# A change to a kernel

A Trainium2 kernel in raw Bass. Each change is traced through the code before it is run; then its result is given, and at the end why.

## The inputs

From the reference program:

~~~python
kernel_name = 'mk_seq_postln_d1_jaxref_r8_41e9c8'
~~~

The reference program's inputs, by name, type and shape:

~~~text
L0_attn_x: float32 [1, 2048, 128]
L0_attn_Wq: float32 [128, 128]
L0_attn_Wk: float32 [128, 128]
L0_attn_Wv: float32 [128, 128]
L0_ffn_wqkv: float32 [2, 128, 1536]
L0_ffn_q_scale: float32 [2, 64]
L0_ffn_k_scale: float32 [2, 64]
L0_ffn_wo: float32 [2, 512, 128]
L0_ffn_ln_g: float32 [2, 128]
L0_ffn_ln_b: float32 [2, 128]
L0_ffn_w1: float32 [2, 128, 682]
L0_ffn_b1: float32 [2, 682]
L0_ffn_w2: float32 [2, 341, 128]
L0_ffn_b2: float32 [2, 128]
~~~

## The kernel

This version passes the check below. Parts that the changes do not touch are left out, as marked.

~~~python
import concourse.bass as bass
from concourse import mybir
from contextlib import ExitStack
import numpy as np
P = 128
N = 2048
TILES = N // P
D = 128
DEPTH = 2
HEADS = 8
DH = 64
PAIRS = HEADS // 2
WINDOW = 64
INNER = HEADS * DH
HID = int(D * 4 * 2 / 3)
CHUNKS = [(c, min(P, HID - c)) for c in range(0, HID, P)]
GROUP = 512
GROUPS = N // GROUP
AHEAD = 5
NEG = -3.0e38
EPS = 1e-5
NORM_BANK = (1, 2, 3, 7)
NORM_PARTS = (slice(0, 14), slice(14, 16))
HALVES = ((0, 64), (64, 128))
def build(nc, x, w_qkv1, rope1, w_qkv, q_scale, k_scale, w_o, ln_g, ln_b, w_1, b_1, w_2, b_2, xpos, out):
# ... lines 26 to 32 left out
    with ctx:
        def sb(name, shape, dt=F):
            return ctx.enter_context(nc.sbuf_tensor(name, shape, dt))
        def sem(name):
            return ctx.enter_context(nc.semaphore(name))
        ident = sb("ident", [P, P])
# ... lines 39 to 51 left out
        b1 = sb("b1", [P, DEPTH, 2, len(CHUNKS)])
# ... lines 53 to 55 left out
        x0 = sb("x0", [P, N + 1])
        xa = sb("xa", [P, N + 1])
        xb = sb("xb", [P, N + 1])
        flat = scaled[:].rearrange("p a s t d -> p (a s t d)")
        x_tok = flat[:, 0:N].rearrange("p (t d) -> p t d", d=D)
# ... lines 61 to 64 left out
        rope = arena[:, 0:2 * N].rearrange("p (a n) -> p a n", a=2)
        xt, qt, kt = (arena[:, N * a:N * (a + 1)] for a in (2, 3, 4))
        v1 = arena[:, 5 * N:6 * N].rearrange("p (t d) -> p t d", d=D)
        vx = arena[0:1, 6 * N:7 * N].rearrange("p (t d) -> p t d", d=D)
        rope_tmp = arena[:, 7 * N:7 * N + 2 * GROUP].rearrange("p (a n) -> p a n", a=2)
        stats = sb("stats", [P, TILES, 6])
        mean_var = sb("mean_var", [P, TILES, 2])
        std = sb("std", [P, TILES])
        rstd = sb("rstd", [P, TILES])
        nmax = sb("nmax", [P, 2])
        bias = sb("bias", [P, 2])
# ... lines 76 to 84 left out
        pbuf = big[:, 0:2 * N].rearrange("p (u n) -> p u n", u=2)
        ptb = big[:, 2 * N:2 * N + 1024].rearrange("p (b n) -> p b n", b=2)
        ptx = big[:, 2 * N + 1024:2 * N + 1152]
# ... lines 88 to 99 left out
        eps = sb("eps", [P, 1])
        hc, rs, hn, sqf = (arena[:, N * a:N * (a + 1)] for a in range(4))
        ge, gu = big[:, 0:len(CHUNKS) * GROUP], big[:, N:N + len(CHUNKS) * GROUP]
        hn_hi, hn_lo, gu_hi, gu_lo = (nc.alloc_sbuf_tensor_at(f"{n}", [P, N], R, offset=arena_at + 4 * N * (4 + a))
                                      for a, n in enumerate(("hn_hi", "hn_lo", "gu_hi", "gu_lo")))
        fin = arena[:, 0:N]
        y_out = arena[:, N:2 * N].rearrange("p (t d) -> p t d", d=D)
        ps = ctx.enter_context(nc.psum_tensor("ps", [P, 8, 512], F))
# ... lines 108 to 114 stand in the diff
        s_vx = [sem(f"v1_rows_moved_{j}") for j in range(GROUPS)]
        s_s1, s_m1, s_b1, s_e1 = sem("scores1"), sem("max1"), sem("bias1"), sem("exp1")
        s_t1, s_pv1, s_ri1, s_o1 = sem("p1_transposed"), sem("out1"), sem("rinv1"), sem("res1")
        s_te1 = {"scalar": sem("pt1_saved_by_scalar"), "vector": sem("pt1_saved_by_vector")}
        s_bs, s_ba, s_sd, s_rd, s_ln1 = sem("bn_stats"), sem("bn_aggr"), sem("std_made"), sem("rstd_made"), sem("normed")
        s_ve, s_eps = sem("var_eps"), sem("eps_made")
        s_x0p, s_x0, s_xac = sem("x0_in_psum"), sem("x0_saved"), sem("xa_copied")
        s_hs, s_hl, s_proj, s_sq, s_qs, s_vsv, s_ks, s_ss = [sem(n) for n in (
            "hs_high_staged", "hs_low_staged", "qkv_in_psum", "squared", "q_saved", "v_saved", "k_saved", "sumsq_made")]
        s_nm, s_nq, s_nr = sem("norm_clipped"), sem("norm_rooted"), sem("norm_inverted")
        s_qn, s_tc, s_ts, s_qr = sem("qk_normed"), sem("times_cos"), sem("times_sin"), sem("qk_rotated")
        s_tt, s_kev, s_qev = sem("qk_transposed"), sem("kt_saved"), sem("qt_saved")
        s_s, s_mx, s_exp, s_inv, s_pn = [sem(n) for n in (
            "scores", "score_max", "score_exp", "exp_inv", "probs")]
        s_pt, s_pte, s_pv, s_oe, s_y, s_xb = [sem(n) for n in (
            "probs_transposed", "pt_saved", "pv_in_psum", "ot_saved", "attn_y", "xb_made")]
        s_vout = [sem("v_written_0"), sem("v_written_1")]
        s_vst = [sem("v_staged_0"), sem("v_staged_1")]
        s_cp, s_hc, s_sqf, s_vp2, s_ln, s_rs, s_hr, s_hn = [sem(n) for n in (
            "centred_in_psum", "centred_saved", "centred_squared", "var_in_psum", "var_log", "rstd_row", "hn_scaled", "hn_made")]
        s_g, s_a, s_ge, s_gu, s_y2, s_xf = [sem(n) for n in (
# ... lines 136 to 142 stand in the diff
        def tiles_in_pairs(eng, first, loop_from, loop_to, last, step):
            for t in range(first, loop_from):
                step(t, t % 2)
            with eng.Fori(loop_from // 2, loop_to // 2) as pair:
                for u in range(2):
# ... lines 148 to 153 left out
        def keys1(i):
            return min(P * (i + 1) + 1, N)
# ... lines 156 to 158 left out
        for i in range(TILES):
            lots = [list(range(k, min(k + 4, i + 1))) for k in range(0, i + 1, 4)]
            lots += [None] * (keys1(i) > P * (i + 1))
            for n, keys in enumerate(lots):
# ... lines 163 to 172 left out
        def save1(eng, copy, lot):
            _, keys, who, _ = LOTS[lot]
            eng.wait_ge(s_t1, lot + 1)
            after(eng, s_pv1, lot - 1)
            if keys is None:
                ins = copy(ptx[0:1, :], ps[0:1, 4 + lot % 2, 0:P])
            else:
                m = P * len(keys)
                ins = copy(ptb[:, lot % 2, 0:m], ps[:, 4 + lot % 2, 0:m])
            ins.then_inc(s_te1[who], 1)
# ... lines 183 to 185 left out
        def _(sp):
            for j in range(GROUPS):
                sp.dma_start(x_tok[:, 4 * j:4 * j + 4, :], x.rearrange("b (t p) d -> p (b t) d", p=P)[:, 4 * j:4 * j + 4, :]).then_inc(s_x[j], 16)
                if j == 0:
                    sp.dma_start(w1st[:], w_qkv1.rearrange("a p e -> p a e")).then_inc(s_w1st, 16)
            for j in range(GROUPS):
                part = slice(GROUP * j, GROUP * (j + 1))
                sp.dma_start(rope[:, :, part], rope1.rearrange("a p n -> p a n")[:, :, part]).then_inc(s_rope[j], 16)
# ... lines 194 to 197 left out
            for l in range(DEPTH):
# ... lines 199 to 205 left out
                for j, v in enumerate((ln_g, ln_b, b_2)):
# ... lines 207 to 214 left out
            sp.wait_ge(s_x0p, GROUPS)
            load_tables()
            for l in range(DEPTH):
# ... lines 218 to 223 left out
                def stage(t, u):
                    T = TILES * l + t
                    after(sp, s_pv, T - 1)
# ... lines 227 to 230 left out
                if l + 1 < DEPTH:
# ... lines 232 to 234 left out
                if l + 1 < DEPTH:
                    sp.wait_ge(s_qr, TILES * (l + 1))
                    load_tables()
            for j in range(GROUPS):
                sp.wait_ge(s_fo, 4 * (j + 1))
                sp.dma_start(out.rearrange("b (t p) d -> p (b t) d", p=P)[:, 4 * j:4 * j + 4, :],
                             y_out[:, 4 * j:4 * j + 4, :]).then_inc(s_out, 16)
            sp.wait_ge(s_out, 16 * GROUPS)
        @block.gpsimd
        def _(pool):
            g = nc.gpsimd
            steps = [0]
            def chain(ins):
                steps[0] += 1
                ins.then_inc(s_cchain, 1)
                pool.wait_ge(s_cchain, steps[0])
            chain(g.memset(ident[:], 0.0))
# ... lines 252 to 257 stand in the diff
            chain(g.memset(average[:], 1.0 / D))
            chain(g.tensor_scalar(centre[:], ident[:], -1.0 / D, None, ALU.add))
            for m in (mask2, mask2_first):
                chain(g.memset(m[:], 0.0))
                for a, b in HALVES:
                    for w in range(2):
                        for half in range(2):
                            own = half == w
                            v = m[a:b, :, w, half, :]
                            chain(g.affine_select(out=v, in_=v, compare_op=ALU.is_ge, fill=NEG, base=0,
                                                  pattern=[[0, 2], [-1 if own else 1, WINDOW]],
                                                  channel_multiplier=1 if own else -1))
# ... lines 270 to 278 stand in the diff
                splits[0] += 1
                pool.wait_ge(s_wsplit, splits[0])
                g.tensor_tensor(lo, w, hi.bitcast(F), ALU.subtract).then_inc(semaphore, 1)
            def split_wqkv(l):
                pool.wait_ge(s_wqkv, 16 * (l + 1))
                after(pool, s_proj, 3 * TILES * l)
                split(wqkv_hi[:], wqkv_lo[:], wqkv[:], s_wq)
            def split_w12(l):
                pool.wait_ge(s_wrest, 16 * 28)
                after(pool, s_y2, GROUPS * l)
                split(w1_hi[:], w1_lo[:], w1[:, l], s_w12)
                for c, (o, m) in enumerate(CHUNKS):
# ... lines 291 to 294 left out
            for l in range(DEPTH):
                src = xa if l else x0
                if l:
                    pool.wait_ge(s_xf, 2 * GROUPS * l)
                else:
                    pool.wait_ge(s_x0, 2 * GROUPS)
                def stage_h(t, u):
                    T = TILES * l + t
                    after(pool, s_proj, 3 * (T - 1))
                    g.tensor_copy(hs_hi[:, u, :], src[:, bass.ds(P * t, P)]).then_inc(s_hs, 1)
                tiles_in_pairs(pool, 0, 2, TILES, TILES, stage_h)
                def scale_tables(t):
                    row = bass.ds(t, 1)
                    cos, sin = (scaled[:, c, :, row, :].rearrange("p s o d -> p s (o d)") for c in range(2))
                    g.tensor_tensor(cos, cos, qkscale[:, l], ALU.mult).then_inc(s_scaled, 1)
                    for h in range(2):
                        o, i = slice(32 * h, 32 * h + 32), slice(32 * (1 - h), 32 * (1 - h) + 32)
                        g.tensor_tensor(sin[:, :, o], sin[:, :, o], qkscale[:, l, :, i], ALU.mult).then_inc(s_scaled, 1)
# ... lines 313 to 317 left out
                def front(t, T):
                    pool.wait_ge(s_scaled, 3 * T + 3)
                    pool.wait_ge(s_qn, T + 1)
                    after(pool, s_tt, 2 * T)
                    g.tensor_tensor(tc.rearrange("p (s h) d -> p s h d", s=2), qn.rearrange("p (s h) d -> p s h d", s=2),
                                    scaled[:, 0, :, bass.ds(t, 1), :].to_broadcast([P, 2, HEADS, DH]),
                                    ALU.mult).then_inc(s_tc, 1)
                def step(t, u):
# ... lines 326 to 328 left out
                    if not (isinstance(t, int) and t < 0):
                        pool.wait_ge(s_inv, T + 1)
                        after(pool, s_pt, 2 * T)
                        g.tensor_tensor(pr.rearrange("p (b k) -> p b k", b=8), sc[u].rearrange("p (b k) -> p b k", b=8),
                                        sinv[:, :, None].to_broadcast([P, 8, P]), ALU.mult).then_inc(s_pn, 1)
# ... lines 334 to 336 left out
                if l + 1 < DEPTH:
                    split_wqkv(l + 1)
                for j in range(GROUPS):
                    part = slice(GROUP * j, GROUP * (j + 1))
# ... lines 341 to 347 stand in the diff
                    part = slice(GROUP * j + h, GROUP * (j + 1) + h)
                    g.tensor_tensor(fin[a:b, GROUP * j:GROUP * (j + 1)], xa[a:b, part], x0[a:b, part],
                                    ALU.add).then_inc(s_fs, 1)
# ... lines 351 to 357 stand in the diff
                if t % 4 == 3:
                    ins.then_inc(s_xtp, 1)
            pe.wait_ge(s_w1st, 16)
            def project1(j):
                pe.wait_ge(s_xt, j + 1)
                after(pe, s_v, j)
# ... lines 364 to 368 left out
                for s in range(2):
                    after(pe, s_rsn, 2 * j + s - 1)
                    for r in range(2):
                        ins = mm(ps[:, 4 + 2 * s + r, :], w1st[:, 2 * s + r, :], xt[:, GROUP * j:GROUP * (j + 1)],
                                 start=True, stop=True)
                    ins.then_inc(s_qkp, 1)
                pe.wait_ge(s_rsn, 2 * j + 1)
                for a in range(4):
                    t = 4 * j + a
# ... lines 378 to 383 stand in the diff
                d, e = P * i, min(P * (i + 1), n)
                masked = (d // 512, (n - 1) // 512)
                for c in range(0, n, 512):
                    m = min(512, n - c)
                    mm(ps[:, c // 512, 0:m], qt[:, P * i:P * (i + 1)], kt[:, c:c + m], start=True,
                       stop=c // 512 not in masked, skip_group_check=True)
                ins = mm(ps[:, d // 512, d % 512:d % 512 + P], ident_bf[:], mask1[:, 0:P], start=False, stop=True, skip_group_check=True)
                if n > e:
                    ins = mm(ps[:, e // 512, e % 512:e % 512 + 1], ident_bf[:], mask1[:, P:P + 1], start=False, stop=True, skip_group_check=True)
                ins.then_inc(s_s1, 1)
            def transpose1(lot):
# ... lines 395 to 397 left out
                if keys is None:
                    ins = tr(ps[0:1, bank, 0:P], pbuf[:, i % 2, P * (i + 1):P * (i + 1) + 1], ident[:])
                else:
                    for a, k in enumerate(keys):
                        ins = tr(ps[:, bank, P * a:P * (a + 1)], pbuf[:, i % 2, P * k:P * (k + 1)], ident[:])
                ins.then_inc(s_t1, 1)
            def product1(lot):
                i, keys, _, _ = LOTS[lot]
                await_saved1(pe, lot)
                if keys is None:
                    pe.wait_ge(s_vx[(i + 1) // 4], 16)
                    ins = mm(ps[:, 6 + i % 2, 0:P], ptx[0:1, :], vx[0:1, i + 1, :], start=False, stop=True)
                else:
                    for a, k in enumerate(keys):
                        ins = mm(ps[:, 6 + i % 2, 0:P], ptb[:, lot % 2, P * a:P * (a + 1)], v1[:, k, :],
                                 start=k == 0, stop=lot == ends1[i] - 1 and a == len(keys) - 1)
                ins.then_inc(s_pv1, 1)
            def output1(i):
# ... lines 416 to 423 left out
                after(pe, s_o1, i - 1)
# ... lines 425 to 439 left out
            for t in range(TILES):
                pe.wait_ge(s_ln1, t + 1)
                ins = tr(ps[:, t // 4, P * (t % 4):P * (t % 4 + 1)], x_tok[:, t, :], ident[:])
                if t % 4 == 3:
                    ins.then_inc(s_x0p, 1)
            for l in range(DEPTH):
                pe.wait_ge(s_wq, l + 1)
                if l == 0:
                    pe.wait_ge(s_x0, 2 * GROUPS)
                def project(t, u):
# ... lines 450 to 454 left out
                    for a in range(3):
                        part = slice(INNER * a, INNER * (a + 1))
                        mm(ps[:, 3 * u + a, :], hs_hi[:, u, :], wqkv_hi[:, part], start=True, stop=False)
                        mm(ps[:, 3 * u + a, :], hs_hi[:, u, :], wqkv_lo[:, part], start=False, stop=False)
                        mm(ps[:, 3 * u + a, :], hs_lo[:, u, :], wqkv_hi[:, part], start=False, stop=True).then_inc(s_proj, 1)
# ... lines 460 to 462 left out
                def transposes(t, T, u):
# ... lines 464 to 466 left out
                    for s, bank in ((1, 0), (0, 1)):
                        for g in range(PAIRS):
                            c = INNER * s + P * g
                            ins = tr(ps[:, bank, P * g:P * (g + 1)], qr[:, c:c + P], ident[:])
                        ins.then_inc(s_tt, 1)
                def scores(t, T, u):
# ... lines 473 to 478 left out
                    for b in range(2):
# ... lines 480 to 485 left out
                        for g in (2 * b, 2 * b + 1):
                            for w, keys in enumerate((even, odd)):
                                c = 256 * (g % 2) + P * w
                                ins = mm(ps[:, 2 + b, c:c + P], qbd[:, g, w].rearrange("p h q -> p (h q)"), keys[:, g],
                                         start=False, stop=True, skip_group_check=True)
                        ins.then_inc(s_s, 1)
                def transpose_probs(t, T):
                    pe.wait_ge(s_pn, T + 1)
                    for b in range(2):
                        for a in range(4):
                            c = 512 * b + P * a
                            ins = tr(ps[:, 4 + b, P * a:P * (a + 1)], pr[:, c:c + P], ident[:])
                        ins.then_inc(s_pt, 1)
                def values(t, T, u):
                    pe.wait_ge(s_vst[u], staged(l, t, u))
                    after(pe, s_oe, 2 * T)
                    for b in range(2):
                        pe.wait_ge(s_pte, 2 * T + b + 1)
                        for a in range(4):
                            g, w = 2 * b + a // 2, a % 2
                            c = 512 * b + P * a
                            ins = mm(ps[:, 6 + b, P * a:P * (a + 1)], (vs if w else vm)[:, u, P * g:P * (g + 1)], pt2[:, c:c + P],
                                     start=True, stop=True)
                    ins.then_inc(s_pv, 1)
                def project_out(t, T, kept):
                    pe.wait_ge(s_kev, kept)
                    pe.wait_ge(s_oe, 2 * T + 2)
                    for g in range(PAIRS):
                        ins = mm(ps[:, 0, 0:P], wo[:, l, g, :], ot[:, g, :], start=g == 0, stop=g == PAIRS - 1)
                    ins.then_inc(s_y, 1)
                def centred(j):
                    pe.wait_ge(s_xb, 2 * (TILES * l + 4 * j + 4))
                    mm(ps[:, NORM_BANK[j], :], centre[:], xb[:, GROUP * j:GROUP * (j + 1)], start=True, stop=True).then_inc(s_cp, 1)
                def variance(j):
                    pe.wait_ge(s_sqf, GROUPS * l + j + 1)
                    mm(ps[:, NORM_BANK[j], :], average[:], sqf[:, GROUP * j:GROUP * (j + 1)], start=True, stop=True).then_inc(s_vp2, 1)
                def step(t, u):
                    T = TILES * l + t
                    exact = isinstance(t, int)
                    ahead = not (exact and t + 1 >= TILES)
                    if not (exact and not 0 <= t < TILES):
                        scores(t, T, u)
                    if not (exact and t < 2):
                        values(t - 2, T - 2, u)
                    if ahead:
                        transposes(t + 1, T + 1, 1 - u)
# ... lines 532 to 553 stand in the diff
                    return mm(o, w[1], x[0], start=False, stop=stop)
                def up(j, J):
                    part = slice(GROUP * j, GROUP * (j + 1))
                    h = (hn_hi[:, part], hn_lo[:, part])
                    pe.wait_ge(s_nlo, J + 1)
                    for c, (o, m) in enumerate(CHUNKS):
                        after(pe, s_gu, 3 * (J - 1) + c + 1)
                        for bank, f, semaphore in ((2 * c, HID + o, s_g), (2 * c + 1, o, s_a)):
                            one_pass(ps[0:m, bank, :], (w1_hi[:, f:f + m], w1_lo[:, f:f + m]), h, True, True).then_inc(semaphore, 1)
                def down(j, J):
                    after(pe, s_xf, 2 * J)
                    for c, (o, m) in enumerate(CHUNKS):
                        part = slice(GROUP * c, GROUP * (c + 1))
                        pe.wait_ge(s_glo, 3 * J + c + 1)
                        ins = one_pass(ps[:, 6, :], (w2_hi[0:m, c, :], w2_lo[0:m, c, :]), (gu_hi[0:m, part], gu_lo[0:m, part]),
# ... lines 569 to 584 stand in the diff
            for j in range(GROUPS):
                act.wait_ge(s_xtp, j + 1)
                act_fn(xt[:, GROUP * j:GROUP * (j + 1)], ps[:, j, :], ACT.Copy).then_inc(s_xt, 1)
            def save_v1(j):
                act.wait_ge(s_vp, j + 1)
                act_fn(v1[:, 4 * j:4 * j + 4, :].rearrange("p t d -> p (t d)"), ps[:, 4, :], ACT.Copy).then_inc(s_v, 1)
            for j in range(2):
                save_v1(j)
            for i in range(TILES + 1):
                if i and i % 4 == 0 and i // 4 + 1 < GROUPS:
                    save_v1(i // 4 + 1)
                if i:
                    for lot in lots_of(i - 1)[:2]:
                        save1(act, lambda o, x: act_fn(o, x, ACT.Copy), lot)
                if i < TILES:
                    act.wait_ge(s_b1, i + 1)
                    if i >= 2:
                        act.wait_ge(s_t1, ends1[i - 2])
# ... lines 603 to 610 stand in the diff
            for l in range(DEPTH):
                def project(t, u):
                    T = TILES * l + t
                    qk = qk_all[:, bass.ds(t, 1), :, :].rearrange("p o h d -> p (o h d)")
                    act.wait_ge(s_proj, 3 * T + 1)
                    after(act, s_ss, T - 1)
                    act_fn(sq[:, u, 0:INNER], ps[:, 3 * u, :], ACT.Square).then_inc(s_sq, 1)
                    act_fn(qk[:, 0:INNER], ps[:, 3 * u, :], ACT.Copy).then_inc(s_qs, 1)
                    act.wait_ge(s_proj, 3 * T + 3)
                    after(act, s_vout[u], 8 * (T - u))
                    act_fn(v_tmp[:, u, :], ps[:, 3 * u + 2, :],
                           ACT.Copy).then_inc(s_vsv, 1)
                    act.wait_ge(s_ks, T + 1)
                    act_fn(sq[:, u, INNER:2 * INNER], qk[:, INNER:2 * INNER], ACT.Square).then_inc(s_sq, 1)
                def root(n):
                    tiles = NORM_PARTS[n]
                    act.wait_ge(s_nm, 2 * l + n + 1)
                    act_fn(ssm[:, tiles], ssm[:, tiles], ACT.Sqrt).then_inc(s_nq, 1)
# ... lines 629 to 631 left out
                def transposed(t, T, u):
                    act.wait_ge(s_tt, 2 * T + 1)
                    act_fn(kring[:, :, u:u + 3:2, :], ps[:, 0, :].rearrange("p (g a k) -> p g a k", g=PAIRS, a=2),
                           ACT.Copy).then_inc(s_kev, 1)
                    act.wait_ge(s_tt, 2 * T + 2)
                    for h, (a, b) in enumerate(HALVES):
                        ins = act_fn(qbd[a:b, :, :, h, :], ps[a:b, 1, :].rearrange("p (g w q) -> p g w q", g=PAIRS, w=2), ACT.Copy)
                        if h:
                            ins.then_inc(s_qev, 1)
                def exponentials(t, T, u):
                    after(act, s_pn, T - 1)
                    after(act, s_inv, T)
                    for c in range(8):
                        if c % 4 == 0:
                            act.wait_ge(s_mx, 2 * T + c // 4 + 1)
                        act_fn(sc[u][:, P * c:P * (c + 1)], ps[:, 2 + c // 4, P * (c % 4):P * (c % 4 + 1)], ACT.Exp,
                               bias=smax[:, c:c + 1], accum_out=ssum[:, c:c + 1]).then_inc(s_exp, 1)
                def save_pt(t, T, u):
                    after(act, s_pv, T)
                    for b in range(2):
                        act.wait_ge(s_pt, 2 * T + b + 1)
                        act_fn(pt2[:, 512 * b:512 * (b + 1)], ps[:, 4 + b, :], ACT.Copy).then_inc(s_pte, 1)
                def save_centred(j):
                    act.wait_ge(s_cp, GROUPS * l + j + 1)
# ... lines 656 to 670 stand in the diff
                    if not (exact and not 0 <= t < TILES):
                        exponentials(t, T, u)
# ... lines 673 to 682 stand in the diff
                    act.wait_ge(s_hn, GROUPS * l + j + 1)
                    act_fn(hn_hi[:, part], hn[:, part], ACT.Copy).then_inc(s_nhi, 1)
                def gelu(J, c):
                    m = CHUNKS[c][1]
                    act.wait_ge(s_g, 3 * J + c + 1)
                    act_fn(ge[0:m, GROUP * c:GROUP * (c + 1)], ps[0:m, 2 * c, :], ACT.Gelu,
                           bias=b1[0:m, l, 1, c:c + 1]).then_inc(s_ge, 1)
                def gated_high(J, c):
                    m, part = CHUNKS[c][1], slice(GROUP * c, GROUP * (c + 1))
# ... lines 692 to 701 stand in the diff
                        hn_high(j + 1)
                    gelu(J, 0)
                    gelu(J, 1)
                    gated_high(J, 0)
# ... lines 706 to 713 stand in the diff
            v.memset(eps[:], EPS).then_inc(s_eps, 1)
            def rope1_chunk(j):
                part = slice(GROUP * j, GROUP * (j + 1))
                dve.wait_ge(s_rope[j], 16)
                for s, dst in enumerate((qt, kt)):
                    n = 2 * j + s
                    dve.wait_ge(s_qkp, n + 1)
                    after(dve, s_qkt, n)
                    for r in range(2):
                        v.tensor_tensor(rope_tmp[:, r, :], ps[:, 4 + 2 * s + r, :], rope[:, r, part],
                                        ALU.mult).then_inc(s_rsn if r else s_rc, 1)
                    dve.wait_ge(s_rc, n + 1)
                    dve.wait_ge(s_rsn, n + 1)
                    v.tensor_tensor(dst[:, part], rope_tmp[:, 0, :], rope_tmp[:, 1, :], ALU.add).then_inc(s_qkt, 1)
            def maximum1(i):
                dve.wait_ge(s_s1, i + 1)
                after(dve, s_e1, i - 1)
# ... lines 731 to 733 left out
                v.tensor_scalar(bias[:, i % 2:i % 2 + 1], nmax[:, i % 2:i % 2 + 1], SCALE1, None, ALU.mult).then_inc(s_b1, 1)
            def residual1(i):
                v.reciprocal(rinv[:, i % 2:i % 2 + 1], rsum[:, i % 2:i % 2 + 1]).then_inc(s_ri1, 1)
                dve.wait_ge(s_ri1, i + 1)
                dve.wait_ge(s_pv1, ends1[i])
                v.scalar_tensor_tensor(x_tok[:, i, :], ps[:, 6 + i % 2, 0:P], rinv[:, i % 2:i % 2 + 1], x_tok[:, i, :],
                                       ALU.mult, ALU.add).then_inc(s_o1, 1)
                dve.wait_ge(s_o1, i + 1)
# ... lines 742 to 753 stand in the diff
                if i < TILES:
# ... lines 755 to 772 stand in the diff
                    T = TILES * l + t
                    dve.wait_ge(s_hs, T + 1)
                    after(dve, s_proj, 3 * (T - 1))
                    v.tensor_tensor(hs_lo[:, u, :], src[:, bass.ds(P * t, P)], hs_hi[:, u, :].bitcast(F), ALU.subtract).then_inc(s_hl, 1)
                def project(t, u):
# ... lines 778 to 785 left out
                def sum_squares(t, u):
                    T = TILES * l + t
                    dve.wait_ge(s_sq, 2 * T + 2)
                    v.tensor_reduce(ss[:, bass.ds(t, 1), :].rearrange("p o h -> p (o h)"), sq[:, u, :].rearrange("p (h d) -> p h d", d=DH),
                                    AX.X, ALU.add).then_inc(s_ss, 1)
                if l:
                    dve.wait_ge(s_xf, 2 * GROUPS * l)
                else:
                    dve.wait_ge(s_x0, 2 * GROUPS)
                stage_low(0, 0)
                def clip(n):
                    tiles = NORM_PARTS[n]
                    dve.wait_ge(s_ss, TILES * l + tiles.stop)
                    v.tensor_scalar(ssm[:, tiles], ss[:, tiles], 1e-24, None, ALU.max).then_inc(s_nm, 1)
                def invert_norm(n):
                    tiles = NORM_PARTS[n]
                    dve.wait_ge(s_nq, 2 * l + n + 1)
                    v.reciprocal(rn[:, tiles], ssm[:, tiles]).then_inc(s_nr, 1)
# ... lines 804 to 809 left out
                def normalise(t, T):
                    after(dve, s_tc, T)
                    after(dve, s_ts, 2 * T)
                    v.tensor_tensor(qn, qk_all[:, bass.ds(t, 1), :, :].rearrange("p o h d -> p (o h) d"),
                                    rn[:, bass.ds(t, 1), :].rearrange("p o h -> p (o h)")[:, :, None].to_broadcast([P, 2 * HEADS, DH]),
                                    ALU.mult).then_inc(s_qn, 1)
                def times_sin(t, T):
                    dve.wait_ge(s_scaled, 3 * T + 3)
# ... lines 818 to 820 left out
                    for h in range(2):
                        o, i = slice(32 * h, 32 * h + 32), slice(32 * (1 - h), 32 * (1 - h) + 32)
                        v.tensor_tensor(th[:, :, :, o], qh[:, :, :, i],
                                        scaled[:, 1, :, bass.ds(t, 1), o].to_broadcast([P, 2, HEADS, 32]),
                                        ALU.mult).then_inc(s_ts, 1)
                def rotate(t, T):
                    dve.wait_ge(s_ts, 2 * T + 2)
                    dve.wait_ge(s_tc, T + 1)
                    v.tensor_tensor(qr, tc.rearrange("p h d -> p (h d)"), ts.rearrange("p h d -> p (h d)"), ALU.add).then_inc(s_qr, 1)
# ... lines 830 to 834 left out
                def invert_sums(t, T, u):
                    dve.wait_ge(s_exp, 8 * T + 8)
                    after(dve, s_pn, T)
                    v.reciprocal(sinv[:], ssum[:]).then_inc(s_inv, 1)
                def save_out(t, T, u):
                    dve.wait_ge(s_pv, T + 1)
                    after(dve, s_y, T)
                    for h, (a, b) in enumerate(HALVES):
                        o = ps[a:b, 6:8, :].rearrange("p b (g w h q) -> p (b g w) h q", g=2, w=2, h=2)
                        v.tensor_copy(ot[a:b].rearrange("p g (w q) -> p (g w) q", w=2), o[:, :, h, :]).then_inc(s_oe, 1)
                def residual(t, T):
                    dve.wait_ge(s_y, T + 1)
                    for h, (a, b) in enumerate(HALVES):
                        c = bass.ds(P * t + h, P)
                        v.tensor_tensor(xb[a:b, c], ps[a:b, 0, 0:P], src[a:b, c], ALU.add).then_inc(s_xb, 1)
                def step(t, u):
                    T = TILES * l + t
                    exact = isinstance(t, int)
                    ahead = not (exact and t + 2 >= TILES)
                    now = not (exact and not 0 <= t < TILES)
                    behind = not (exact and t < 2)
# ... lines 856 to 869 left out
                    if exact and t == -2:
# ... lines 871 to 874 left out
                for j in range(GROUPS):
                    J = GROUPS * l + j
                    part = slice(GROUP * j, GROUP * (j + 1))
                    dve.wait_ge(s_hc, J + 1)
                    dve.wait_ge(s_rs, J + 1)
# ... lines 880 to 894 stand in the diff
                        part = slice(GROUP * c, GROUP * (c + 1))
                        dve.wait_ge(s_ghi, 3 * J + c + 1)
                        v.tensor_tensor(gu_lo[0:m, part], gu[0:m, part], gu_hi[0:m, part].bitcast(F), ALU.subtract).then_inc(s_glo, 1)
                def residual2(j, J):
                    dve.wait_ge(s_y2, J + 1)
                    for h, (a, b) in enumerate(HALVES):
# ... lines 901 to 926 stand in the diff
    angle = np.arange(N, dtype=np.float32)[:, None] * theta[None, :]
    cos, sin = np.cos(angle).astype(np.float32), np.sin(angle).astype(np.float32)
    sign = np.where(np.arange(D) % 2 == 0, -1.0, 1.0).astype(np.float32)
    return np.ascontiguousarray(np.stack([np.repeat(cos, 2, 1).T, (np.repeat(sin, 2, 1) * sign).T]))
def xpos_constants():
# ... lines 932 to 934 left out
    t = np.arange(N, dtype=f)
    freqs = t[:, None] * inv[None, :]
    base = (half + f(0.4 * DH)) / f(1.4 * DH)
    power = (t - f(N // 2)) / f(WINDOW // 2)
    scale = np.power(base[None, :], power[:, None]).astype(f)
    both = lambda a: np.concatenate([a, a], -1).astype(f)
    cos, sin, scale = both(np.cos(freqs)), both(np.sin(freqs)), both(scale)
    sign = np.where(np.arange(DH) < DH // 2, -1.0, 1.0).astype(f)
    of_cos, of_sin = [cos * scale * f(8), cos / scale], [sin * scale * sign * f(8), sin / scale * sign]
    return np.ascontiguousarray(np.stack([np.stack(of_cos), np.stack(of_sin)]))
def kernel(L0_attn_x, L0_attn_Wq, L0_attn_Wk, L0_attn_Wv, L0_ffn_wqkv, L0_ffn_q_scale, L0_ffn_k_scale, L0_ffn_wo,
# ... lines 946 to 964 left out
    out = nc.dram_tensor("out", (1, N, D), mybir.dt.float32, kind="ExternalOutput").ap()
# ... lines 966 to 968 left out
~~~

## The check

Each version is built for the chip and then run in the instruction-level simulator with its race detector on. The run must end, and the outputs must be finite and agree with the reference within bounds. A version can fail by a data race, a semaphore race, a deadlock, NaN or inf, wrong values, a read of memory that it has not written, or a refusal by the build. The simulator fills memory that was never written with NaN and refuses most reads of bytes that still belong to an earlier tile.

## Change 1, to the kernel above

~~~diff
--- before.py
+++ after.py
@@ -108,7 +108,7 @@
         s_x, s_rope = [[sem(f"{n}_loaded_{j}") for j in range(GROUPS)] for n in ("x", "rope")]
         s_w1st, s_wqkv, s_wrest, s_tab, s_qks = [sem(n) for n in (
             "w1st_loaded", "wqkv_loaded", "wrest_loaded", "tables_loaded", "qkscale_loaded")]
-        s_const, s_cchain, s_scaled = sem("constants_made"), sem("constants_step"), sem("tables_scaled")
+        s_id, s_const, s_cchain, s_scaled = sem("ident_made"), sem("constants_made"), sem("constants_step"), sem("tables_scaled")
         s_xtp, s_xt = sem("xt_in_psum"), sem("xt_saved")
         s_qkp, s_rc, s_rsn, s_qkt = sem("qk_in_psum"), sem("rope_cos"), sem("rope_sin"), sem("qk_roped")
         s_vp, s_v = sem("v1_in_psum"), sem("v1_saved")
@@ -136,7 +136,8 @@
             "gate_in_psum", "value_in_psum", "gelu_made", "gated", "ffn_y", "ffn_out")]
         s_wsplit, s_wq, s_w12, s_nhi, s_nlo, s_ghi, s_glo = [sem(n) for n in (
             "weight_hi", "wqkv_split", "w12_split", "hn_hi_made", "hn_lo_made", "gated_hi", "gated_lo")]
-        s_fs, s_ft, s_fo, s_out = sem("final_sum"), sem("final_in_psum"), sem("final_normed"), sem("out_written")
+        s_fs, s_fs3, s_fcopy = sem("final_sum"), sem("final_sum_of_last_group"), sem("final_copied")
+        s_ft, s_fo, s_out = sem("final_in_psum"), sem("final_normed"), sem("out_written")
         def after(eng, semaphore, value):
             if not isinstance(value, int) or value > 0:
                 eng.wait_ge(semaphore, value)
@@ -252,6 +253,8 @@
             chain(g.affine_select(out=ident[:], in_=ident[:], compare_op=ALU.not_equal, fill=1.0, base=0,
                                   pattern=[[-1, P]], channel_multiplier=1))
             chain(g.tensor_copy(ident_bf[:], ident[:]))
+            g.memset(x0[0:64, N:N + 1], 0.0).then_inc(s_id, 1)
+            pool.wait_ge(s_id, 1)
             chain(g.memset(mask1[:], 0.0))
             chain(g.affine_select(out=mask1[:], in_=mask1[:], compare_op=ALU.is_ge, fill=NEG, base=1,
                                   pattern=[[-1, P + 1]], channel_multiplier=1))
@@ -270,9 +273,10 @@
             chain(g.memset(mask2_first[:, :, 0, 1, :], NEG))
             for buffer in (qbd, kring, vm):
                 chain(g.memset(buffer[:], 0.0))
-            for buffer in (x0, xa, xb):
+            for buffer in (xa, xb):
                 chain(g.memset(buffer[64:128, 0:1], 0.0))
-            g.memset(x0[0:64, N:N + 1], 0.0).then_inc(s_const, 1)
+            g.memset(x0[64:128, 0:1], 0.0).then_inc(s_const, 1)
+            pool.wait_ge(s_const, 1)
             splits = [0]
             def split(hi, lo, w, semaphore):
                 g.tensor_copy(hi, w).then_inc(s_wsplit, 1)
@@ -341,7 +345,7 @@
                     pool.wait_ge(s_nhi, GROUPS * l + j + 1)
                     g.tensor_tensor(hn_lo[:, part], hn[:, part], hn_hi[:, part].bitcast(F), ALU.subtract).then_inc(s_nlo, 1)
             pool.wait_ge(s_nlo, GROUPS * DEPTH)
-            for j in range(GROUPS):
+            for j in range(GROUPS - 1):
                 pool.wait_ge(s_xf, 2 * (GROUPS * (DEPTH - 1) + j + 1))
                 for h, (a, b) in enumerate(HALVES):
                     after(pool, s_fs, 2 * j + h)
@@ -351,7 +355,7 @@
         @block.tensor
         def _(pe):
             mm, tr = nc.tensor.matmul, nc.tensor.transpose
-            pe.wait_ge(s_const, 1)
+            pe.wait_ge(s_id, 1)
             for t in range(TILES):
                 pe.wait_ge(s_x[t // 4], 16)
                 ins = tr(ps[:, t // 4, P * (t % 4):P * (t % 4 + 1)], x_tok[:, t, :], ident[:])
@@ -378,6 +382,8 @@
                     ins = mm(ps[:, 4, P * a:P * (a + 1)], xt[:, P * t:P * (t + 1)], w1st[:, 4, :], start=True, stop=True)
                 ins.then_inc(s_vp, 1)
             def scores1(i):
+                if i == 0:
+                    pe.wait_ge(s_const, 1)
                 pe.wait_ge(s_qkt, 2 * min(GROUPS, (i + 1) // 4 + 1))
                 after(pe, s_e1, i)
                 n = keys1(i)
@@ -532,22 +538,22 @@
                     if exact and t == TILES:
                         pe.wait_ge(s_qev, TILES * (l + 1))
                         centred(0)
-                        project_out(t - 2, T - 2, T)
-                        pe.wait_ge(s_exp, 8 * TILES * (l + 1))
-                        centred(1)
-                        centred(2)
-                        variance(0)
                     if not (exact and not 1 <= t <= TILES):
                         transpose_probs(t - 1, T - 1)
                     if exact and t == TILES:
-                        variance(1)
-                        variance(2)
-                    elif not (exact and t < 2):
+                        pe.wait_ge(s_exp, 8 * TILES * (l + 1))
+                        centred(1)
+                    if exact and t == TILES + 1:
+                        for j in range(3):
+                            variance(j)
+                    if not (exact and t < 2):
                         project_out(t - 2, T - 2, T + 2 if ahead else TILES * (l + 1))
+                    if exact and t == TILES:
+                        centred(2)
                 tiles_in_pairs(pe, -1, 2, TILES - 2, TILES + 2, step)
                 centred(3)
                 variance(3)
-                pe.wait_ge(s_ln, 2 * (l + 1) - 1)
+                pe.wait_ge(s_ln, GROUPS * (l + 1))
                 def one_pass(o, w, x, start, stop):
                     mm(o, w[0], x[0], start=start, stop=False)
                     mm(o, w[0], x[1], start=False, stop=False)
@@ -569,16 +575,26 @@
                                        c == 0, c == len(CHUNKS) - 1)
                     ins.then_inc(s_y2, 1)
                 pe.wait_ge(s_w12, 4 * (l + 1))
+                def final_transposes(j):
+                    if j == GROUPS - 1:
+                        pe.wait_ge(s_fs3, 2)
+                    else:
+                        pe.wait_ge(s_fs, 2 * (j + 1))
+                    after(pe, s_fcopy, j)
+                    for t in range(4):
+                        ins = tr(ps[:, 7, P * t:P * (t + 1)], fin[:, GROUP * j + P * t:GROUP * j + P * (t + 1)], ident[:])
+                    ins.then_inc(s_ft, 1)
                 for j in range(GROUPS + 1):
                     if j < GROUPS:
                         up(j, GROUPS * l + j)
+                    if l == DEPTH - 1 and j == GROUPS:
+                        final_transposes(2)
                     if j:
                         down(j - 1, GROUPS * l + j - 1)
-            for t in range(TILES):
-                pe.wait_ge(s_fs, 2 * (t // 4 + 1))
-                ins = tr(ps[:, t // 4, P * (t % 4):P * (t % 4 + 1)], fin[:, P * t:P * (t + 1)], ident[:])
-                if t % 4 == 3:
-                    ins.then_inc(s_ft, 1)
+                    if l == DEPTH - 1 and 2 <= j < GROUPS:
+                        final_transposes(j - 2)
+                if l == DEPTH - 1:
+                    final_transposes(3)
         @block.scalar
         def _(act):
             act_fn = nc.scalar.activation
@@ -603,8 +619,9 @@
                         act.wait_ge(s_ri1, i - 1)
                     act_fn(pbuf[:, i % 2, 0:keys1(i)], ps[:, 0:4, :].rearrange("p b n -> p (b n)")[:, 0:keys1(i)], ACT.Exp,
                            bias=bias[:, i % 2:i % 2 + 1], scale=SCALE1, accum_out=rsum[:, i % 2:i % 2 + 1]).then_inc(s_e1, 1)
-            act.wait_ge(s_ve, 1)
-            act_fn(std[:], std[:], ACT.Sqrt).then_inc(s_sd, 1)
+            for n, tiles in enumerate((slice(0, 12), slice(12, 16))):
+                act.wait_ge(s_ve, n + 1)
+                act_fn(std[:, tiles], std[:, tiles], ACT.Sqrt).then_inc(s_sd, 1)
             for j in range(GROUPS):
                 act.wait_ge(s_x0p, j + 1)
                 act_fn(x0[0:64, GROUP * j:GROUP * (j + 1)], ps[0:64, j, :], ACT.Copy).then_inc(s_x0, 1)
@@ -656,15 +673,10 @@
                     centred = ps[:, NORM_BANK[j], :]
                     act_fn(hc[:, GROUP * j:GROUP * (j + 1)], centred, ACT.Copy).then_inc(s_hc, 1)
                     act_fn(sqf[:, GROUP * j:GROUP * (j + 1)], centred, ACT.Square).then_inc(s_sqf, 1)
-                def inverse_std2(a, b):
+                def variance_logs(a, b):
                     act.wait_ge(s_vp2, GROUPS * l + b)
                     for j in range(a, b):
-                        ins = act_fn(rs[:, GROUP * j:GROUP * (j + 1)], ps[:, NORM_BANK[j], :], ACT.Ln, bias=eps[:, 0:1])
-                    ins.then_inc(s_ln, 1)
-                    act.wait_ge(s_ln, 2 * l + (a > 0) + 1)
-                    for j in range(a, b):
-                        part = slice(GROUP * j, GROUP * (j + 1))
-                        act_fn(rs[:, part], rs[:, part], ACT.Exp, scale=-0.5).then_inc(s_rs, 1)
+                        act_fn(rs[:, GROUP * j:GROUP * (j + 1)], ps[:, NORM_BANK[j], :], ACT.Ln, bias=eps[:, 0:1]).then_inc(s_ln, 1)
                 def step(t, u):
                     T = TILES * l + t
                     exact = isinstance(t, int)
@@ -673,10 +685,12 @@
                     if not (exact and t + 1 >= TILES):
                         transposed(t + 1, T + 1, 1 - u)
                     if exact and t == TILES:
-                        for j in range(3):
-                            save_centred(j)
+                        save_centred(0)
                     if not (exact and t < 1):
                         save_pt(t - 1, T - 1, 1 - u)
+                    if exact and t == TILES:
+                        save_centred(1)
+                        save_centred(2)
                 tiles_in_pairs(act, -1, 2, TILES - 2, TILES + 1, step)
                 def hn_high(j):
                     part = slice(GROUP * j, GROUP * (j + 1))
@@ -692,10 +706,17 @@
                     act.wait_ge(s_gu, 3 * J + c + 1)
                     after(act, s_y2, J)
                     act_fn(gu_hi[0:m, part], gu[0:m, part], ACT.Copy).then_inc(s_ghi, 1)
-                inverse_std2(0, 3)
+                def final_copy(j):
+                    act.wait_ge(s_ft, j + 1)
+                    act_fn(y_out[:, 4 * j:4 * j + 4, :].rearrange("p t d -> p (t d)"), ps[:, 7, :], ACT.Copy).then_inc(s_fcopy, 1)
+                variance_logs(0, 3)
+                save_centred(3)
+                variance_logs(3, 4)
+                for j in range(GROUPS):
+                    part = slice(GROUP * j, GROUP * (j + 1))
+                    act.wait_ge(s_ln, GROUPS * l + j + 1)
+                    act_fn(rs[:, part], rs[:, part], ACT.Exp, scale=-0.5).then_inc(s_rs, 1)
                 hn_high(0)
-                save_centred(3)
-                inverse_std2(3, 4)
                 for j in range(GROUPS):
                     J = GROUPS * l + j
                     if j + 1 < GROUPS:
@@ -706,8 +727,14 @@
                     gelu(J, 2)
                     gated_high(J, 1)
                     gated_high(J, 2)
-            act.wait_ge(s_ve, 2)
-            act_fn(std[:], std[:], ACT.Sqrt).then_inc(s_sd, 1)
+                    if l == DEPTH - 1 and j >= 2:
+                        final_copy(j - 2)
+                if l == DEPTH - 1:
+                    final_copy(2)
+                    act.wait_ge(s_ve, 3)
+                    act_fn(std[:, 0:12], std[:, 0:12], ACT.Sqrt).then_inc(s_sd, 1)
+            act.wait_ge(s_ve, 4)
+            act_fn(std[:, 12:16], std[:, 12:16], ACT.Sqrt).then_inc(s_sd, 1)
         @block.vector
         def _(dve):
             v = nc.vector
@@ -742,12 +769,22 @@
                 v.bn_stats(stats[:, i, :], x_tok[:, i, :]).then_inc(s_bs, 1)
                 dve.wait_ge(s_bs, i + 1)
                 v.bn_aggr(mean_var[:, i, :], stats[:, i, :]).then_inc(s_ba, 1)
-            def inverse_std(n):
-                dve.wait_ge(s_ba, TILES * n)
-                v.tensor_scalar(std[:], mean_var[:, :, 1], EPS, None, ALU.add).then_inc(s_ve, 1)
-                dve.wait_ge(s_sd, n)
-                v.reciprocal(rstd[:], std[:]).then_inc(s_rd, 1)
-                dve.wait_ge(s_rd, n)
+            def inverse_std(n, tiles):
+                var_eps(n, tiles)
+                invert_std(n, tiles)
+            def var_eps(n, tiles):
+                dve.wait_ge(s_ba, TILES * (n // 2) + tiles.stop)
+                v.tensor_scalar(std[:, tiles], mean_var[:, tiles, 1], EPS, None, ALU.add).then_inc(s_ve, 1)
+            def invert_std(n, tiles):
+                dve.wait_ge(s_sd, n + 1)
+                v.reciprocal(rstd[:, tiles], std[:, tiles]).then_inc(s_rd, 1)
+                dve.wait_ge(s_rd, n + 1)
+            def normalise1(t):
+                v.tensor_scalar(x_tok[:, t, :], x_tok[:, t, :], mean_var[:, t, 0:1], rstd[:, t:t + 1],
+                                ALU.subtract, ALU.mult).then_inc(s_ln1, 1)
+            def save_x0(j):
+                dve.wait_ge(s_x0p, j + 1)
+                v.tensor_copy(x0[64:128, GROUP * j + 1:GROUP * (j + 1) + 1], ps[64:128, j, :]).then_inc(s_x0, 1)
             for j in range(2):
                 rope1_chunk(j)
             for i in range(TILES + 1):
@@ -755,18 +792,41 @@
                     maximum1(i)
                 if i and i % 4 == 0 and i // 4 + 1 < GROUPS:
                     rope1_chunk(i // 4 + 1)
+                if i == TILES:
+                    var_eps(0, slice(0, 12))
                 if i:
                     for lot in lots_of(i - 1)[2:]:
                         save1(dve, v.tensor_copy, lot)
+                if i == TILES:
+                    invert_std(0, slice(0, 12))
+                    for t in range(4):
+                        normalise1(t)
+                if i:
                     dve.wait_ge(s_e1, i)
                     residual1(i - 1)
-            inverse_std(1)
-            for t in range(TILES):
-                v.tensor_scalar(x_tok[:, t, :], x_tok[:, t, :], mean_var[:, t, 0:1], rstd[:, t:t + 1],
-                                ALU.subtract, ALU.mult).then_inc(s_ln1, 1)
+            var_eps(1, slice(12, 16))
+            for t in range(4, 12):
+                normalise1(t)
+            invert_std(1, slice(12, 16))
+            for t in range(12, 16):
+                normalise1(t)
             for j in range(GROUPS):
-                dve.wait_ge(s_x0p, j + 1)
-                v.tensor_copy(x0[64:128, GROUP * j + 1:GROUP * (j + 1) + 1], ps[64:128, j, :]).then_inc(s_x0, 1)
+                save_x0(j)
+            def final_tile(t):
+                return ps[:, 7, P * (t % 4):P * (t % 4 + 1)] if t >= 12 else y_out[:, t, :]
+            def final_stats(j):
+                if j == 3:
+                    dve.wait_ge(s_ft, j + 1)
+                else:
+                    dve.wait_ge(s_fcopy, j + 1)
+                for t in range(4 * j, 4 * j + 4):
+                    v.bn_stats(stats[:, t, :], final_tile(t)).then_inc(s_bs, 1)
+                for t in range(4 * j, 4 * j + 4):
+                    dve.wait_ge(s_bs, TILES + t + 1)
+                    v.bn_aggr(mean_var[:, t, :], stats[:, t, :]).then_inc(s_ba, 1)
+            def final_norm(t):
+                v.tensor_scalar(y_out[:, t, :], final_tile(t), mean_var[:, t, 0:1], rstd[:, t:t + 1],
+                                ALU.subtract, ALU.mult).then_inc(s_fo, 1)
             for l in range(DEPTH):
                 src = xa if l else x0
                 def stage_low(t, u):
@@ -880,15 +940,14 @@
                     v.tensor_tensor(hn[:, part], hc[:, part], rs[:, part], ALU.mult).then_inc(s_hr, 1)
                     dve.wait_ge(s_hr, J + 1)
                     v.tensor_scalar(hn[:, part], hn[:, part], cols[:, l, 0:1], cols[:, l, 1:2], ALU.mult, ALU.add).then_inc(s_hn, 1)
-                def gate(J):
-                    for c, (o, m) in enumerate(CHUNKS):
-                        part = slice(GROUP * c, GROUP * (c + 1))
-                        dve.wait_ge(s_a, 3 * J + c + 1)
-                        dve.wait_ge(s_ge, 3 * J + c + 1)
-                        after(dve, s_ghi, 3 * (J - 1) + c + 1)
-                        after(dve, s_glo, 3 * (J - 1) + c + 1)
-                        v.scalar_tensor_tensor(gu[0:m, part], ps[0:m, 2 * c + 1, :], b1[0:m, l, 0, c:c + 1],
-                                               ge[0:m, part], ALU.add, ALU.mult).then_inc(s_gu, 1)
+                def gate(J, c):
+                    m, part = CHUNKS[c][1], slice(GROUP * c, GROUP * (c + 1))
+                    dve.wait_ge(s_a, 3 * J + c + 1)
+                    dve.wait_ge(s_ge, 3 * J + c + 1)
+                    after(dve, s_ghi, 3 * (J - 1) + c + 1)
+                    after(dve, s_glo, 3 * (J - 1) + c + 1)
+                    v.scalar_tensor_tensor(gu[0:m, part], ps[0:m, 2 * c + 1, :], b1[0:m, l, 0, c:c + 1],
+                                           ge[0:m, part], ALU.add, ALU.mult).then_inc(s_gu, 1)
                 def gated_low(J):
                     after(dve, s_y2, J)
                     for c, (o, m) in enumerate(CHUNKS):
@@ -901,26 +960,33 @@
                         part = slice(GROUP * j + h, GROUP * (j + 1) + h)
                         v.scalar_tensor_tensor(xa[a:b, part], ps[a:b, 6, :], cols[a:b, l, 2:3], xb[a:b, part],
                                                ALU.add, ALU.add).then_inc(s_xf, 1)
-                for j in range(GROUPS + 1):
+                for j in range(GROUPS):
                     J = GROUPS * l + j
-                    if j < GROUPS:
-                        gate(J)
-                    if j == GROUPS - 1:
-                        gated_low(J)
+                    gate(J, 0)
+                    gate(J, 1)
+                    if j < GROUPS - 1:
+                        gate(J, 2)
                     if j:
                         residual2(j - 1, J - 1)
-                    if j < GROUPS - 1:
-                        gated_low(J)
-            tile = lambda t: ps[:, t // 4, P * (t % 4):P * (t % 4 + 1)]
-            for t in range(TILES):
-                dve.wait_ge(s_ft, t // 4 + 1)
-                v.bn_stats(stats[:, t, :], tile(t)).then_inc(s_bs, 1)
-                dve.wait_ge(s_bs, TILES + t + 1)
-                v.bn_aggr(mean_var[:, t, :], stats[:, t, :]).then_inc(s_ba, 1)
-            inverse_std(2)
-            for t in range(TILES):
-                v.tensor_scalar(y_out[:, t, :], tile(t), mean_var[:, t, 0:1], rstd[:, t:t + 1],
-                                ALU.subtract, ALU.mult).then_inc(s_fo, 1)
+                    if j == GROUPS - 1:
+                        gate(J, 2)
+                    gated_low(J)
+                    if l == DEPTH - 1 and j >= 2:
+                        final_stats(j - 2)
+                if l == DEPTH - 1:
+                    final_stats(2)
+                    inverse_std(2, slice(0, 12))
+                    for t in range(12):
+                        final_norm(t)
+                residual2(GROUPS - 1, GROUPS * (l + 1) - 1)
+            dve.wait_ge(s_xf, 2 * GROUPS * DEPTH)
+            for h, (a, b) in enumerate(HALVES):
+                part = slice(GROUP * 3 + h, GROUP * 4 + h)
+                v.tensor_tensor(fin[a:b, GROUP * 3:GROUP * 4], xa[a:b, part], x0[a:b, part], ALU.add).then_inc(s_fs3, 1)
+            final_stats(3)
+            inverse_std(3, slice(12, 16))
+            for t in range(12, 16):
+                final_norm(t)
 def rope_constants():
     i = np.arange(D // 2, dtype=np.float32)
     theta = np.power(np.float32(10000.0), (np.float32(-2.0) * i / np.float32(D)).astype(np.float32)).astype(np.float32)
~~~

### Trace

1. Hunks in order.
- Semaphores: adds `s_id`, `s_fs3`, `s_fcopy`.
- Pool: the `x0[0:64, N]` memset moves early onto `s_id`; `x0[64:128, 0]` now carries `s_const`; the final sum covers groups 0..2.
- PE: first wait is `s_id`; `scores1(0)` waits `s_const`; `centred`, `variance`, `project_out` reordered at t=16, 17 (banks 0, 1, 2, 3, 7); the `s_ln` wait becomes 4(l+1); `final_transposes` into bank 7.
- ACT: first sqrt split 0:12 / 12:16; `s_ln` once per group; `save_centred` reordered; `final_copy` bank 7 to `y_out`; final sqrt split.
- DVE: split inverse std; early `normalise1`; `gate(J, c)`; `final_stats`, `final_norm`; group 3 sum into `fin` on `s_fs3`.

2. `s_id`. `chain` waits for each of the `ident` and `ident_bf` writes before the `s_id` memset issues, so `s_id`=1 covers `ident`. The masks, `average`, `centre`, `qbd`, `kring` are read by PE only after `scores1(0)` waits `s_const`. The other engines reach those buffers through PE semaphores raised later. Closed by `pe.wait_ge(s_const, 1)`.

3. First norm, counts. At i=16 DVE has run `residual1(0..14)`, `s_ba`=15; `var_eps(0)` needs 12, `s_ve`=1. ACT at i=16 saves `lots_of(15)[:2]`, then waits `s_ve` 1, `s_sd`=1. Tile 15 has keys1=2048, four lots; DVE saves lots 2, 3 after `var_eps`. ACT's saves need products of tile 14 lots, which DVE saved at i=15. No cycle. `var_eps(1)` needs `s_ba` 16, met by `residual1(15)`; `s_ve`=2, `s_sd`=2, `s_rd`=2. `s_ln1` counts tiles 0..15 in order, matching `pe.wait_ge(s_ln1, t + 1)`. The x0 transposes into banks 0..3 follow all attention matmuls on PE; the last reader, exp(15), precedes `transpose1` of tile 15 through a wait in left-out lines 416 to 423.

4. Attention tail, t=16 (l=0, T=16). PE: `values(14)`, `s_qev` 16, `centred(0)` bank 1, `transpose_probs(15)`, `s_exp` 128, `centred(1)` bank 2, `project_out(14)` bank 0 with kept=16, `centred(2)` bank 3. `s_xb` needs are 8, 16, 24 (tiles up to 11), long met. ACT: `save_centred(0)`, `save_pt(15)` (needs `s_pv` 15 from `values(14)`, `s_pt` 31, 32), `save_centred(1)`, `save_centred(2)`. Cycle? `project_out(14)` needs `s_oe` 30 from DVE `save_out(14)`, which needs `s_pv` 15 and `s_y` 14; nothing from ACT's tail. The DVE step order stands in left-out lines. Bank 0 reuse: `save_out(14)` follows `residual(13)` in the same arrangement as the steady loop, where `project_out(t-2)` ends the step.

5. t=17. `values(15)` needs `s_pte` 32, given by `save_pt(15)`. `variance(0..2)` wait `s_sqf` 1..3; the Square is the last ACT read of each bank, and the ACT queue is strict FIFO per the Trainium skill, PSUM page. `centred(3)` writes bank 7 after `project_out(15)`, which waited `s_oe` 32: DVE's reads of banks 6:8 are complete. ACT: `variance_logs(0, 3)` waits `s_vp2` 3, `save_centred(3)` waits `s_cp` 4, `variance_logs(3, 4)` waits 4. PE produces them in that order. `s_ln` reaches 4 per layer; PE waits 4(l+1), so banks 1, 2, 3 are free before `up`. Each Exp waits its own Ln by count 4l+j+1.

6. FFN order, DVE. `gate(J,0..2)`, `residual2(j-1)`, `gated_low(J)`. PE: up(j), down(j-1). down(J) needs `s_glo` of J and `s_xf` 2J; `residual2(j-1)` now precedes `gated_low(J)` always. up(j+1) needs only `s_gu` of J. No cycle in layer 0.

7. Arena aliasing. `fin` is `hc` (arena 0:N), `y_out` is `rs` (N:2N). The last readers are DVE's `hn = hc * rs`, all four before the FFN loop. Pool waits `s_nlo` 8 before writing `fin`. `final_copy(0)` follows ACT's `hn_high(3)`, which waited `s_hn` 8, itself after `s_hr`. DVE's `fin` group 3 write comes after its own `s_hr` waits. All ordered. The skewed read of `xa[64:128]` columns 1537..2048 matches the columns `residual2(3)` writes; `s_xf` 16 is awaited. `x0` column 2048 for partitions 64:128 comes from `save_x0(3)`, covered by DVE's `s_x0` wait.

8. Final phase, l=1, PE: up0; up1, down0; up2, down1, ft0; up3, down2, ft1; ft2, down3; ft3.
- ft0: `s_fs` 2 needs `s_xf` 10, `residual2(0)` at DVE j=1, needing down0. Bank 7 last reader: Ln of group 3, covered by `s_ln` 8.
- ACT j=2: `hn_high(3)`, gelu(6, 0..2), `gated_high(6)` (`s_y2` 6 is down1), then `final_copy(0)`. None needs up3. ft0 precedes up3 and needs nothing from it.
- DVE j=2: gates, `residual2(1)`, `gated_low(6)`, `final_stats(0)` waits `s_fcopy` 1. Met.
- ft1: `s_fs` 4 needs `s_xf` 12; `s_fcopy` 1. Met. ACT j=3 `gated_high(7)` needs `s_y2` 7 (down2), then `final_copy(1)` needs `s_ft` 2.
- ft2: `s_fs` 6 needs `s_xf` 14, `residual2(2)` at DVE j=3; `s_fcopy` 2 needs ACT through `gated_high(7,2)`, which needs `gate(7,2)`, after `residual2(2)`, needing only down2. No dependence on down3.
- down3 needs `gated_low(7)`, before `final_stats(1)`. `final_copy(2)` needs `s_ft` 3; `final_stats(2)` then runs.
- `residual2(3)` comes after `final_norm(0..11)`; ft3 waits `s_fs3` 2 and `s_fcopy` 3. No cycle.

9. Final counts. `s_bs` is 16 after the first norm; tile t raises it to 16+t+1, all from DVE in order. `var_eps(2)`: 16·1+12=28, `s_ve`=3; ACT waits 3, `s_sd`=3, `s_rd`=3. `var_eps(3)`: 16+16=32, `s_ve`=4, `s_sd`=4. `s_fo` counts tiles in order for the store's 4(j+1). Overwrites of `stats`, `mean_var`, `std`, `rstd`: earlier readers are covered via `s_ln1` to PE to `s_x0p` back to DVE. `final_norm` rewrites `y_out` in place after `bn_aggr` waited on the `bn_stats` reads. Tiles 12..15 read bank 7 after `s_ft` 4; ACT's last bank 7 read completed before ft3 by `s_fcopy` 3, so no two engines share the bank. Each DVE op has at most one PSUM input; `fin` inputs `xa[a:b]`, `x0[a:b]` start in one quadrant.

10. Layer boundary. Layer 1 projections write banks 0..5 after `s_xf` 8 via Pool and DVE staging, unchanged. `s_fs` stays Pool-only, `s_fs3` DVE-only, `s_fcopy` ACT-only, so no wait on these is met by mixed increments. Three more semaphores add to roughly a hundred, under the 256 per core; the builder's own reserve is not printed.

11. No fault follows from the printed lines. The riskiest new access is the repeated reuse of bank 7 between PE transposes and ACT copies, closed by `after(pe, s_fcopy, j)` and `act.wait_ge(s_ft, j + 1)`. Residual risk lies in the left-out DVE step order at t=16, 17 and the semaphore budget. The forecast is a pass.

Verdict before the run: it passes the check (chance of passing: 77 in 100).

### Result

The version passed the check.

## Why change 1 passed

A near version failed with a data race:

~~~text
RaceCondition: Serialization hazard (Pool instruction with Q7 core 0 writing SBUF partitions 64-79 then Pool instruction with Q7 core 4 writing SBUF partitions 64-79): the earlier instruction is Pool instruction #38 and engine Pool is only synchronized with Pool instructions through #37 when the current instruction issues; two Q7 cores both reading, or both writing, the same 16 SBUF partitions at the same time can corrupt data and hang the Pool engine (seen on trn2 hardware). Make the Pool engine wait for the earlier instruction's completion before it issues the current one.
Earlier instruction:
[cut]
~~~

From that version to this one:

~~~diff
--- before.py
+++ after.py
@@ -277,4 +277,5 @@
                 chain(g.memset(buffer[64:128, 0:1], 0.0))
             g.memset(x0[64:128, 0:1], 0.0).then_inc(s_const, 1)
+            pool.wait_ge(s_const, 1)
             splits = [0]
             def split(hi, lo, w, semaphore):
~~~

The tightest place is the end of Pool's setup. The change swaps the memset that carries `s_const` from `x0[0:64, N:N + 1]` to `x0[64:128, 0:1]`, and this memset is not wrapped in `chain`. The added `pool.wait_ge(s_const, 1)` makes Pool wait for its completion before the next Pool instruction issues. Without that line the near version failed: Q7 core 0 writing partitions 64-79, then core 4 writing 64-79, with Pool synchronized only through #37 while the earlier instruction is #38.

The message as printed does not name the pair. The single added line waits for this memset alone, and it cleared the fault, so this memset is the earlier instruction. The later one is likely the 128-partition `g.tensor_copy(hi, w)` in `split`; the first call that reaches it is among the left-out lines.

The deciding rule comes from the message: two Q7 cores must not both read, or both write, the same 16 partitions at once.

In the original kernel `chain` covered the `[64:128]` memset of `x0`. Its unwaited memset started at partition 0, so likely each core kept the same partitions as in the following instruction. The moved `x0[0:64]` memset now has `pool.wait_ge(s_id, 1)`; its removal is not run. Behaviour on the chip is not run.

The trace in hindsight. The pass was forecast without examining the place the near version exposes. Step 1 omitted `pool.wait_ge(s_const, 1)`, step 2 did not check Pool's own order between the `s_const` memset and Pool's next instruction, and step 11 named bank 7 as the riskiest access. Steps 8 and 9 carried the forecast, and their counts recompute correctly.

Step 6 is false in "up(j+1) needs only `s_gu` of J": `up` also waits `s_nlo`, value J+2 for group j+1. Its DVE order, with `gate(J,0..2)` before `residual2(j-1)`, is also false for j = 3, where the code issues `gate(J, 2)` after `residual2(2)`; step 8 has that order right.

Step 3 rested on left-out waits in `output1`, step 4 on the left-out DVE step order, and step 10 on an unprinted semaphore reserve; the printed semaphores total 109. The pass settles these three doubts for the build and the simulator.

To carry over. When a change moves a Pool instruction out of a wait-after-each chain, or changes its start partition, check that a wait or an explicit drain on Pool covers its completion before the next Pool instruction that accesses the same partitions in the same way (both read, or both write) from a different start partition, even in another buffer.
